# A change to a kernel

A Trainium2 kernel in raw Bass. Each change is traced through the code before it is run; then its result is given, and at the end why.

## The inputs

The reference program's inputs, by name, type and shape:

~~~text
x: float32 [8, 512, 512]
ctx_768: float32 [8, 512, 384]
L0_xattn_Wv: float32 [256, 512]
L0_xattn_bv: float32 [256]
L0_xattn_Wt: float32 [256, 384]
L0_xattn_bt: float32 [256]
L0_ffn_w1: float32 [2048, 512]
L0_ffn_conv_w: float32 [2048, 1, 3]
L0_ffn_conv_b: float32 [2048]
L0_ffn_w2: float32 [512, 2048]
L1_xattn_w_q: float32 [512, 512]
L1_xattn_b_q: float32 [512]
L1_xattn_w_k: float32 [384, 512]
L1_xattn_b_k: float32 [512]
L1_xattn_w_v: float32 [384, 512]
L1_xattn_b_v: float32 [512]
L1_xattn_w_o: float32 [512, 512]
L1_xattn_b_o: float32 [512]
L1_ffn_W_r: float32 [512, 512]
L1_ffn_W_k: float32 [512, 512]
L1_ffn_W_v: float32 [512, 512]
L1_ffn_mu_r: float32 [512]
L1_ffn_mu_k: float32 [512]
~~~

## The kernel

This version passes the check below. Parts that the changes do not touch are left out, as marked.

~~~python
from contextlib import ExitStack
import numpy as np
import concourse.bass as bass
from concourse import mybir
F32 = mybir.dt.float32
F16 = mybir.dt.float16
BF16 = mybir.dt.bfloat16
ALU = mybir.AluOpType
ACT = mybir.ActivationFunctionType
AX = mybir.AxisListType
P = 128
B, S, D = 8, 512, 512
DC, H0, F = 384, 256, 2048
NH, DH = 16, 32
TT = S // P
KD, KC, KH, KF = D // P, DC // P, H0 // P, F // P
NG = 4
# ... lines 18 to 20 left out
WS = 64.0
MROW = 3 * DH
MS = 64.0
class Tally:
    def __init__(self, sem, per, by=1, credited=None):
        self.sem, self.per, self.by = sem, per, by
        if credited is not None:
            credited.append(self)
    def count(self, b, k):
        return b * (self.per * self.by) + k * self.by + 1
    def wait(self, eng, b, k):
        n = self.count(b, k)
        if isinstance(n, int) and n <= 1:
            return
        eng.wait_ge(self.sem, n)
        if not isinstance(n, int) and eng.engine in (mybir.EngineType.Pool, mybir.EngineType.DVE, mybir.EngineType.SP):
            eng.nop(nofuse=True)
def program(nc, x_d, ctx_d, wv_d, bv_d, wt_d, bt_d, w1_d, cw_d, cb_d, w2_d,
            wq_d, bq_d, wk_d, bk_d, wvv_d, bvv_d, wo_d, bo_d, wr_d, wkk_d, wvo_d, mur_d, muk_d, out_d):
    with ExitStack() as ctx:
        X = ctx.enter_context(nc.sbuf_tensor("X", [P, B * TT * D], F32))
        ident = ctx.enter_context(nc.sbuf_tensor("ident", [P, P], F32))
        ones = ctx.enter_context(nc.sbuf_tensor("ones", [P, P], F32))
        mhalf = ctx.enter_context(nc.sbuf_tensor("mhalf", [P, TT], F32))
        banks = [ctx.enter_context(nc.psum_tensor(f"bank{i}", [P, 512], F32)) for i in range(8)]
        def tile(b, q):
            return X[:, bass.ds(b * (TT * D) + q * D, D)]
        wsum = ctx.enter_context(nc.sbuf_tensor("wsum", [P, 2 * B], F32))
        env = dict(nc=nc, wsum=wsum, X=X, ident=ident, ones=ones, mhalf=mhalf, banks=banks, tile=tile)
        with ExitStack() as ffn:
# ... lines 51 to 64 stand in the diff
    s_st, s_mv, s_ve, s_rstd, s_z, s_T = (tally(n, per) for n, per in
                                          (("st", TT), ("mv", TT), ("ve", 1), ("rstd", 1), ("z", TT), ("T", KD)))
    def stats(e, b, q):
# ... lines 68 to 70 left out
    def moments(e, b):
# ... lines 72 to 74 left out
    def normalise(e, b, tiles=range(TT)):
# ... lines 76 to 92 left out
    def chunk(e, b, c, bank, src=None):
# ... lines 94 to 96 left out
    def tensor(e, b, T, free, ready=None, src=None):
# ... lines 98 to 104 left out
def load_split(items, s_raw, s_hi, s_lo):
    def sync(e, which=range(len(items))):
        for n in which:
            src, stage, hi, lo = items[n]
            e.dma_start(stage.rearrange("p (c n) -> p c n", n=src.shape[2]), src).then_inc(s_raw[n], 16)
    def scalar(e, which=range(len(items))):
        for n in which:
            src, stage, hi, lo = items[n]
            e.wait_ge(s_raw[n], 16)
            e.activation(hi, stage, ACT.Copy, scale=WS).then_inc(s_hi, 1)
    def vector(e, which=range(len(items))):
        for n in which:
            src, stage, hi, lo = items[n]
            e.wait_ge(s_hi, n + 1)
            e.scalar_tensor_tensor(lo, stage, WS, hi, ALU.mult, ALU.subtract).then_inc(s_lo, 1)
    return sync, scalar, vector
# ... lines 121 to 123 left out
def cosine_attention(env, x_d, ctx_d, wv_d, bv_d, wt_d, bt_d, raw, w1_d, w2_d):
    nc, X, tile, banks, ident, ones = (env[k] for k in ("nc", "X", "tile", "banks", "ident", "ones"))
    with ExitStack() as ctx:
        sb = lambda n, shape, dt=F32: ctx.enter_context(nc.sbuf_tensor("a_" + n, shape, dt))
        sem = lambda n: ctx.enter_context(nc.semaphore("a_" + n))
        a = dict(st=sb("st", [P, TT, 6]), mv=sb("mv", [P, TT, 2]), ve=sb("ve", [P, TT]), rstd=sb("rstd", [P, TT]),
                 z=sb("z", [P, TT, D]))
        zh, zl = sb("zh", [P, KD, S], F16), sb("zl", [P, KD, S], F16)
        cf, ch, cl = sb("cf", [P, KC, S]), sb("ch", [P, KC, S], F16), sb("cl", [P, KC, S], F16)
        wvh, wvl = sb("wvh", [P, KD * H0], F16), sb("wvl", [P, KD * H0], F16)
# ... lines 134 to 141 left out
        T, PB, NT, NV, DB = banks[0:2] + banks[6:8], banks[2:4], banks[4], banks[5], banks[6:8] + banks[2:4]
        credited = []
        tally = lambda n, per, by=1: Tally(sem(n), per, by, credited)
        s_x, s_cf = tally("x", 1, 16), tally("cf", 1, 16)
        s_hi, s_lo, s_bias, s_const, s_ws = (sem(n) for n in ("hi", "lo", "bias", "const", "ws"))
        s_raw, s_next = [sem(f"raw{i}") for i in range(2)], [sem(f"next{i}") for i in range(2)]
        s_zh, s_zl = tally("zh", KD), tally("zl", KD)
# ... lines 149 to 155 left out
        stats, moments, normalise, ln_p, chunk, ln_t, s_T, s_z, s_rstd = norm_tools(env, a, sem, tally, s_x, parts=True)
        stage = pf[:, :, :].rearrange("p m s -> p (m s)")
        ws, wa, wvec = load_split([
# ... lines 159 to 184 left out
        def _(e):
# ... lines 186 to 200 left out
            def add(b):
# ... lines 202 to 212 left out
            def step(b, last):
                split(b, 0)
                split(b, 1)
                if not last:
                    ln_p(e, b + 1)
                    centre(b + 1)
                split(b, 2)
                split(b, 3)
                if not last:
                    context(b + 1)
                add(b)
            steps(e, step)
        @block.scalar
        def _(e):
            def high(b, c):
                s_proj.wait(e, b, 0)
                s_T.wait(e, b, c + 1)
                e.activation(zh[:, c, :], T[c][:, :], ACT.Copy).then_inc(s_zh.sem, 1)
# ... lines 231 to 269 left out
            def step(b, last):
                for i in range(2 * KH):
                    project(b, i)
                root_t(b)
                if not last:
                    context(b + 1)
                    normalised(b + 1, 0)
                    normalised(b + 1, 1)
                root_v(b)
                if not last:
                    normalised(b + 1, 2)
                    normalised(b + 1, 3)
                    for c in range(KD):
                        high(b + 1, c)
# ... lines 284 to 319 left out
            def step(b, last):
                if not last:
                    tokens(b + 1)
                weights(b)
                reciprocals(b)
                weight(b, 0)
                weight(b, 1)
                weigh(b, 0)
                weigh(b, 1)
                weight(b, 2)
                weight(b, 3)
                weigh(b, 2)
                weigh(b, 3)
                if not last:
                    for c in range(KD):
                        low(b + 1, c)
            steps(e, step)
        @block.tensor
        def _(e):
            e.wait_ge(s_const, 4)
            def project(b, i):
# ... lines 341 to 350 left out
                k, wh, wl, ih, il = (KD, wvh, wvl, zh, zl) if v else (KC, wth, wtl, ch, cl)
# ... lines 352 to 381 left out
            def transposed(b, c, prev=None):
                if c == 0:
                    s_z.wait(e, b, TT)
                if prev is not None and c < 2:
                    s_zl.wait(e, prev, c + 1)
                if prev is not None and c >= 2:
                    s_y.wait(e, prev, c - 1)
                chunk(e, b, c, T[c])
# ... lines 390 to 392 left out
            def step(b, last):
                for i in range(2 * KH):
                    project(b, i)
                norms_t(b)
                norms_v(b, (0, 1))
                dots(b, 0)
                norms_v(b, (2, 3))
                for q in range(1, TT):
                    dots(b, q)
                if not last:
                    for c in range(KD):
                        transposed(b + 1, c, b)
            steps(e, step)
def ternary_ffn(env, raw, w1_d, cw_d, cb_d, w2_d):
    nc, X, tile, banks, ident, ones = (env[k] for k in ("nc", "X", "tile", "banks", "ident", "ones"))
    with ExitStack() as ctx:
        sb = lambda n, shape, dt=F32: ctx.enter_context(nc.sbuf_tensor("f_" + n, shape, dt))
        sem = lambda n: ctx.enter_context(nc.semaphore("f_" + n))
        credited = []
        tally = lambda n, per, by=1: Tally(sem(n), per, by, credited)
# ... lines 413 to 417 left out
        NG, NQ = 8, 8
# ... lines 419 to 421 left out
        others = w2raw[:, NQ * S:].rearrange("p (j s i) -> p j s i", s=S, i=2)
        zhs, zls = sb("zh", [P, 2, KD, S], F16), sb("zl", [P, 2, KD, S], F16)
        zh = lambda odd, c: zhs[:, odd, c, :]
        zl = lambda odd, c: zls[:, odd, c, :]
# ... lines 426 to 429 left out
        part, top = sb("part", [P, S]), sb("top", [P, S])
# ... lines 431 to 436 left out
        GROUPS = ((0, NG), (NG, 14), (14, KF))
# ... lines 438 to 446 left out
        s_wd, s_ws, s_wp, s_wm, s_wt, s_wq, s_c = (sem(n) for n in ("wd", "ws", "wp", "wm", "wt", "wq", "c"))
        s_zh, s_zl = tally("zh", KD), tally("zl", KD)
# ... lines 449 to 455 left out
        s_l2, s_res = tally("l2", KF + TT - 1), tally("res", TT)
        s_tm = sem("tm")
        stats, moments, normalise, ln_p, chunk, ln_t, s_T, s_z, s_rstd = norm_tools(env, a, sem, tally, parts=True)
# ... lines 459 to 514 left out
            def step(b, odd, has_a, has_c, ahead, ahead2):
                for j in range(KF):
                    if has_c:
                        for r in in_step(lambda r: SCALED[r] - KF, j):
                            scaled(b - 2, odd, r)
                    if has_a:
                        for r in in_step(lambda r: SCALED[r], j):
                            scaled(b - 1, 1 - odd, r)
                    if ahead2 and j == 9:
                        ln_p(e, b + 2)
                        centre(b + 2)
                    tap(b, odd, j)
# ... lines 527 to 538 left out
        def _(e):
            def high(b, odd, c, bank):
                s_h.wait(e, b - 1, 0)
                s_T.wait(e, b, c + 1)
                e.activation(zh(odd, c), bank[:, :], ACT.Copy).then_inc(s_zh.sem, 1)
            def middle(b, odd, j):
                s_g.wait(e, b, j - NY + 1)
                s_h.wait(e, b, j + 1)
                e.activation(y[:, j % NY, :], hb(odd, j), ACT.Identity, bias=cb[:, j:j + 1],
                             scale=cwm[:, 3 * j + 1:3 * j + 2]).then_inc(s_y.sem, 1)
            def late(b, odd, j):
                s_c3.wait(e, b, j + 1 - NTP if odd or j >= NTP else min(j - 1, 0))
                e.activation(t[:, (j + odd) % NTP, 0:S - 1], hb(odd, j)[:, 1:S], ACT.Copy,
                             scale=cwm[:, 3 * j + 2:3 * j + 3]).then_inc(s_t.sem, 1)
# ... lines 553 to 644 left out
        def _(e):
# ... lines 646 to 689 left out
            def largest(b, odd, k):
                lo, hi = GROUPS[k]
# ... lines 692 to 802 left out
        def _(e):
# ... lines 804 to 840 left out
            def transposed(b, c, has_c):
                if c == 0:
                    s_r2.wait(e, b, TT)
                    s_s2b.wait(e, b - 1, 0)
                elif has_c:
                    s_res.wait(e, b - 3, c)
                chunk(e, b, c, zbank(c))
            def step(b, odd, has_a, has_c, ahead, ahead2):
                for j in range(KF):
                    linear1(b, odd, j)
                    if has_c:
                        for r in in_step(lambda r: SECOND[r] - KF, j):
                            linear2(b - 2, r)
                    if has_a:
                        for r in in_step(lambda r: SECOND[r], j):
                            linear2(b - 1, r, ahead)
                    if not has_a and j == 15:
                        e.wait_ge(s_wq, 2)
                        s_zl.wait(e, b + 1, 1)
                        for i in range(KF):
                            last = e.matmul(AB[:, :], ident16[:, :], w2q[:, i * D:(i + 1) * D],
                                            start=(i == 0), stop=(i == KF - 1))
                        last.then_inc(s_ws, 1)
                    if has_a and j == 4:
                        if not has_c:
                            e.wait_ge(s_wq, 3)
                        maxima(b - 1)
                    if has_a and j == 7:
                        spread(b - 1)
                    if ahead:
                        for c in in_step(lambda c: (10, 11, 12, 12)[c] if c < KD else -1, j):
                            transposed(b + 1, c, has_c)
# ... lines 873 to 886 left out
            s_res.wait(e, B - 1, 0)
            unshift()
            for r in range(KF):
                if r in TAIL_SHARED:
                    e.wait_ge(s_ga.sem, s_ga.count(B - 1, TAIL_SHARED.index(r) + 1))
# ... lines 892 to 912 stand in the diff
    with ExitStack() as ctx:
        sb = lambda n, shape, dt=F32: ctx.enter_context(nc.sbuf_tensor("s_" + n, shape, dt))
        sem = lambda n: ctx.enter_context(nc.semaphore("s_" + n))
        credited = []
        tally = lambda n, per, by=1: Tally(sem(n), per, by, credited)
# ... lines 918 to 937 stand in the diff
        s_cf = tally("cf", 1, 16)
        s_zh, s_zl, s_ch, s_cl = tally("zh", KD), tally("zl", KD), tally("ch", KC), tally("cl", 1)
        s_p, s_qkf, s_qkh, s_qkl = (tally(n, 2 * NG) for n in ("p", "qkf", "qkh", "qkl"))
        s_vp, s_V = tally("vp", NG), tally("V", NG)
        s_sh = [[tally(f"sh{n}{m}", NSH, 16) for n in "qk"] for m in range(NG)]
# ... lines 943 to 945 left out
        s_sc, s_ex, s_pv = tally("sc", 16 * NG), tally("ex", 16 * NG), tally("pv", 16 * NG)
        s_sum, s_dn, s_av = tally("sum", 4 * NG), tally("dn", 8 * NG), tally("av", NG)
# ... lines 948 to 954 stand in the diff
                                                          ("v", KC, wv_d, es, 0), ("o", KD, wo_d, es, KD * D))],
                                  s_raw, s_hi, s_lo)
        def group(b, m, ahead):
            return (b, m + ahead) if m + ahead < NG else (b + 1, m + ahead - NG)
        def steps(step, e, unrolled=False):
            def batch(b, first, last):
                for m in range(NG):
                    step(b, m, first, last)
# ... lines 963 to 973 left out
        def stack(e, b, m, w):
# ... lines 975 to 979 left out
            parts = ((qkh, qkh, qkl), (qkh, qkl, qkh))[w]
# ... lines 981 to 985 left out
        block = ctx.enter_context(nc.Block())
        @block.sync
        def _(e):
            def context(b):
                s_cl.wait(e, b, 0)
                e.dma_start(cf[:, :, :], (ctx_d[bass.ds(b * DC, DC), :]).rearrange("(c p) s -> p c s", p=P))\
                    .then_inc(s_cf.sem, 16)
            def step(b, m, first, last):
                proj = what(b, m, first, last)[0]
                if m == 0 and not last:
                    context(b + 1)
# ... lines 997 to 1002 stand in the diff
            context(0)
            ws(e, (1, 2, 3))
            for dst, src in ((bv, bv_d), (bo, bo_d)):
                e.dma_start(dst[:, :], src).then_inc(s_b, 16)
# ... lines 1007 to 1013 stand in the diff
            s_z.wait(e, 0, TT)
            e.memset(KA[MROW:MROW + 1, :, :, :], MS).then_inc(s_c, 1)
            e.wait_ge(s_c, 1)
            def context(b):
                s_ch.wait(e, b, KC)
                e.tensor_tensor(cl[:, :, :], cf[:, :, :], ch[:, :, :], ALU.subtract).then_inc(s_cl.sem, 1)
            def low(b, m, w):
                s_sh[(m - 1) % NG][w].wait(e, b, NSH if m else 0)
                s_qkh.wait(e, b, 2 * m + w + 1)
                e.tensor_tensor(qkl[:, w, :], qkf[:, :], qkh[:, w, :], ALU.subtract).then_inc(s_qkl.sem, 1)
            def summed(b, m, p, i):
                into, other = (E[:, s + 2 * i:s + 2 * i + 2, :] for s in SLOT[2 * p:2 * p + 2])
                s_pv.wait(e, b, 16 * m + 8 * p + 4)
                s_ex.wait(e, b, 16 * m + 8 * p + 4 + 2 * i + 2)
                e.tensor_tensor(into, into, other, ALU.add).then_inc(s_sum.sem, 1)
            def divided(b, m):
# ... lines 1030 to 1035 stand in the diff
                    if m == 2:
# ... lines 1037 to 1048 stand in the diff
                if div and m != 1:
                    divided(*div)
            context(0)
            e.wait_ge(s_b, 64)
            for m in range(2):
# ... lines 1054 to 1064 stand in the diff
                s_p.wait(e, b, -1)
                s_T.wait(e, b, c + 1)
                e.activation(zh[:, c, :], bank[:, :], ACT.Copy).then_inc(s_zh.sem, 1)
            def context(b, c):
                s_cf.wait(e, b, 1)
                s_vp.wait(e, b, 0)
                e.activation(ch[:, c, :], cf[:, c, :], ACT.Copy).then_inc(s_ch.sem, 1)
            def queries(b, m, w):
                s_qkl.wait(e, b, 2 * m + w)
                s_p.wait(e, b, 2 * m + w + 1)
                e.activation(qkf[:, :], (R6, R7)[w][:, :], ACT.Identity, bias=(bq, bk)[w][:, m:m + 1],
                             scale=1 / WS).then_inc(s_qkf.sem, 1)
# ... lines 1077 to 1099 left out
            def numerators(b, m):
                s_al.wait(e, b, m - 1)
                e.wait_ge(s_pv.sem, s_pv.count(b, 16 * (m + 1)))
                e.activation(AT[:, m % 2, :], NUM[:, :], ACT.Copy).then_inc(s_av.sem, 1)
            def divided(b, m):
                e.wait_ge(s_an.sem, s_an.count(b, m + 1))
# ... lines 1106 to 1108 left out
                e.activation(ath[:, m, :], AT[:, m % 2, :], ACT.Copy).then_inc(s_ah.sem, 1)
            def rows(b, m):
                s_mT.wait(e, b, m + 1)
                s_md[(m - 1) % NG].wait(e, b, 1 if m else 0)
                e.activation(mrow[:, :], MX[0][0:4, :], ACT.Copy, scale=-1.0 / MS).then_inc(s_mrow.sem, 1)
# ... lines 1114 to 1119 stand in the diff
                    for c in range(KC):
                        context(b + 1, c)
                if proj:
                    queries(*proj, 0)
                if div and N_UNIT[m] < 0:
                    numerators(*div)
# ... lines 1126 to 1134 stand in the diff
                        queries(*proj, 1)
                    if proj and u == min(V_UNITS[m][-1] + 1, UNITS - 1):
                        values(*proj)
# ... lines 1138 to 1141 left out
            wa(e, (0,))
            high(0, 0, R7)
            high(0, 1, R6)
            for c in range(KC):
# ... lines 1146 to 1156 left out
            wa(e, (3,))
# ... lines 1158 to 1160 left out
            e.wait_ge(s_lo, 4)
# ... lines 1162 to 1164 left out
            for q in range(TT):
                cols = slice(q * P, (q + 1) * P)
                e.wait_ge(s_an.sem, s_an.count(B - 1, NG) + q)
# ... lines 1168 to 1173 stand in the diff
                s_zh.wait(e, b, c + 1)
                e.tensor_tensor(zl[:, c, :], bank[:, :], zh[:, c, :], ALU.subtract)\
                    .then_inc(s_zl.sem, 1)
# ... lines 1177 to 1184 left out
            def divide(b, m):
                s_av.wait(e, b, m + 1)
                s_rc.wait(e, b, 4 * (m + 1))
                e.tensor_tensor(AT[:, m % 2, :], AT[:, m % 2, :], DEN[:, :], ALU.mult).then_inc(s_an.sem, 1)
            def residual(b, q, bank=R6):
                s_bo.wait(e, b, q + 1)
# ... lines 1191 to 1198 stand in the diff
                    for k in range(MAX_AHEAD):
                        maximum(*nxt, k)
                for u in range(UNITS):
                    if m == 1 and not first and u in RESIDUAL:
# ... lines 1203 to 1208 stand in the diff
                        for i in RC_UNITS[m].get(u, ()):
# ... lines 1210 to 1221 stand in the diff
            moments(e, 0)
            normalise(e, 0)
            wvec(e, (0,))
            for c in range(KD):
                low(0, c, (R7, R6)[c % 2])
            wvec(e, (1, 2))
            for k in range(UNITS):
                maximum(0, 0, k)
            wvec(e, (3,))
            steps(step, e)
            s_av.wait(e, B - 1, NG)
            for i in range(TT):
                cols = slice(i * P, (i + 1) * P)
# ... lines 1235 to 1242 stand in the diff
            def take(i):
                t, b, k = reader[i]
# ... lines 1245 to 1249 left out
            def queries(b, m, w, c):
                n, k, xh, xl = (("q", KD, zh, zl), ("k", KC, ch, cl))[w]
# ... lines 1252 to 1293 left out
            def attend(b, m, t):
                if t == 0:
                    s_av.wait(e, b, m)
                e.wait_ge(s_ex.sem, s_ex.count(b, 16 * m + 4 * t + 4))
# ... lines 1298 to 1300 left out
            def denominators(b, m, p):
                if p == 0:
                    s_an.wait(e, b, m)
                e.wait_ge(s_sum.sem, s_sum.count(b, 4 * m + 2 * p + 2))
# ... lines 1305 to 1316 stand in the diff
                        e.wait_ge(s_al.sem, s_al.count(b, NG) + q)
                    elif q == 0:
                        s_al.wait(e, b, NG)
                    take(i)
                    reader[i] = (s_res, b, q + 1)
                rows = lambda x: lambda c: x[:, c, q * P:(q + 1) * P]
                cols = lambda x: lambda c: x["o"][:, c * D:(c + 1) * D]
                last = product(banks[i][:, :], rows(ath), rows(atl), cols(wh), cols(wl), c, NG)
                if c == NG - 1:
                    last.then_inc(s_o.sem, 1)
            def step(b, m, first, last):
# ... lines 1328 to 1347 left out
                for u in range(UNITS):
                    if u == UNITS - 1 and nxt:
                        rows(*nxt)
# ... lines 1351 to 1358 stand in the diff
                        for q, c in OUTPUT.get(u, ()):
                            output(b - 1, q, c)
                    if proj and u in V_UNITS[m]:
                        values(*proj, V_UNITS[m].index(u))
                    if div and u == DN_LATE:
                        denominators(*div, 1)
                    if u in PV_UNIT:
                        attend(b, m, PV_UNIT.index(u))
            for c in range(KD):
                if c > 1:
                    s_zl.wait(e, 0, c - 1)
# ... lines 1370 to 1385 left out
            e.wait_ge(s_lo, 3)
# ... lines 1387 to 1389 left out
            e.wait_ge(s_lo, 4)
            steps(step, e)
            attend(B - 1, NG - 1, TT - 1)
            denominators(B - 1, NG - 1, 0)
            denominators(B - 1, NG - 1, 1)
# ... lines 1395 to 1401 stand in the diff
        sem = lambda n: ctx.enter_context(nc.semaphore("m_" + n))
        credited = []
# ... lines 1404 to 1436 stand in the diff
                s_out.wait(e, b, 0)
                e.dma_start(out_d[bass.ds(b, 1), :, :].rearrange("o (q p) d -> p (o q) d", p=P),
                            X[:, bass.ds(b * (TT * D), TT * D)].rearrange("p (q d) -> p q d", d=D))\
                    .then_inc(s_out.sem, 16)
            store(0)
            batches(e, 1, B, store)
# ... lines 1443 to 1451 stand in the diff
                    e.tensor_tensor(xl[:, i, :], xf[:, i % 3, :], xh[:, i, :], ALU.subtract).then_inc(s_xl.sem, 1)
            def squared(b):
                s_vp.wait(e, b, 0)
                for m in range(KD):
                    s_kh.wait(e, b, m + 1)
                    e.tensor_tensor(kl[:, m, :], kk[:, m % 3, :], kh[:, m, :], ALU.subtract).then_inc(s_kl.sem, 1)
            def step(b, last):
                if not last:
                    ln_p(e, b + 1)
# ... lines 1461 to 1468 stand in the diff
        @block.scalar
        def _(e):
            def transposed(b):
                s_xf.wait(e, b, 0)
                for c in range(KD):
                    s_T.wait(e, b, c + 1)
                    e.activation(zf[:, c, 1:S + 1], T[c % 2][:, :], ACT.Copy).then_inc(s_zf.sem, 1)
            def mix(b, i):
                if i < 2 * KD:
                    c = i % KD
                    s_zf.wait(e, b, c + 1)
                    s_xf.wait(e, b, max(i - 1, 0))
                    e.activation(part[:, i % 2, :], zf[:, c, 0:S], ACT.Copy, scale=omu[:, i:i + 1])\
                        .then_inc(s_part.sem, 1)
                if i:
                    if i == 1:
                        s_kp.wait(e, b, 0)
                    if i == KD + 1:
                        s_rp.wait(e, b, 0)
                    s_xf.wait(e, b, i)
                    e.activation(xh[:, i - 1, :], xf[:, (i - 1) % 3, :], ACT.Copy).then_inc(s_xh.sem, 1)
            def keys(b):
                s_vp.wait(e, b, 0)
                for m in range(KD):
                    s_kk.wait(e, b, max(m - 1, 0))
                    s_kp.wait(e, b, m + 1)
                    e.activation(kf[:, m % 2, :], KB[m % 2][:, :], ACT.Relu, scale=1 / WS).then_inc(s_kf.sem, 1)
# ... lines 1496 to 1499 left out
                    e.activation(kh[:, m, :], kk[:, m % 3, :], ACT.Copy).then_inc(s_kh.sem, 1)
            def gate(b, q):
# ... lines 1502 to 1511 stand in the diff
                    gate(b, q)
# ... lines 1513 to 1525 stand in the diff
        def _(e):
            def mix(b, i):
                c = i % KD
                s_part.wait(e, b, i + 1)
                s_xl.wait(e, b, max(i - 2, 0))
                e.scalar_tensor_tensor(xf[:, i % 3, :], zf[:, c, 1:S + 1], mu[:, i:i + 1], part[:, i % 2, :],
                                       ALU.mult, ALU.add).then_inc(s_xf.sem, 1)
            def gated(b, q):
                s_r.wait(e, b, q + 1)
                s_vp.wait(e, b, q + 1)
                s_x.wait(e, b, max(q - 1, 0))
                e.scalar_tensor_tensor(y[:, q % 2, :], VB[q % 2][:, :], 1 / WS, r[:, q, :], ALU.mult, ALU.mult)\
                    .then_inc(s_y.sem, 1)
# ... lines 1539 to 1547 stand in the diff
                    if not last:
# ... lines 1549 to 1562 stand in the diff
        def _(e):
            def product(bank, wide_h, wide_l, tall_h, tall_l, n):
# ... lines 1565 to 1569 left out
            def keys(b):
                for m in range(KD):
                    if m == 0:
                        s_xl.wait(e, b, KD)
# ... lines 1574 to 1577 left out
            def gates(b):
                for q in range(TT):
                    if q == 0:
                        s_xl.wait(e, b, 2 * KD)
                    s_r.wait(e, b, max(q - 1, 0))
                    rows = lambda x: lambda c: x[:, KD + c, q * P:(q + 1) * P]
                    product(RB[q % 2][:, :], rows(xh), rows(xl), lambda c: wh[1][:, c * D:(c + 1) * D],
                            lambda c: wl[1][:, c * D:(c + 1) * D], KD).then_inc(s_rp.sem, 1)
            def values(b):
                for q in range(TT):
# ... lines 1588 to 1591 left out
                    product(VB[q % 2][:, :], rows(kh), rows(kl), lambda c: wh[2][:, c * D:(c + 1) * D],
                            lambda c: wl[2][:, c * D:(c + 1) * D], KD).then_inc(s_vp.sem, 1)
            def step(b, last, first=False):
# ... lines 1595 to 1606 stand in the diff
def kernel(**inputs):
    import numpy as _np
# ... lines 1609 to 1612 left out
    col = lambda v: v.reshape(-1, P).T
    wide = lambda v: _np.broadcast_to(v, (P, v.shape[0]))
    laid = [
        ("x", g["x"].reshape(B * S, D)),
# ... lines 1617 to 1640 left out
~~~

## The check

Each version is built for the chip and then run in the instruction-level simulator with its race detector on. The run must end, and the outputs must be finite and agree with the reference within bounds. A version can fail by a data race, a semaphore race, a deadlock, NaN or inf, wrong values, a read of memory that it has not written, or a refusal by the build. The simulator fills memory that was never written with NaN and refuses most reads of bytes that still belong to an earlier tile.

## Change 1, to the kernel above

~~~diff
--- before.py
+++ after.py
@@ -51,14 +51,19 @@
             raw = [ffn.enter_context(nc.sbuf_tensor(n, [P, KD * F], F32)) for n in ("w1raw", "w2raw")]
             cosine_attention(env, x_d, ctx_d, wv_d, bv_d, wt_d, bt_d, raw, w1_d, w2_d)
             ternary_ffn(env, raw, w1_d, cw_d, cb_d, w2_d)
-        softmax_attention(env, ctx_d, wq_d, bq_d, wk_d, bk_d, wvv_d, bvv_d, wo_d, bo_d)
-        channel_mix(env, wr_d, wkk_d, wvo_d, mur_d, muk_d, out_d)
-def credit(nc, tallies):
+        with ExitStack() as both:
+            sm = lambda n, shape, dt=F32: both.enter_context(nc.sbuf_tensor("sm_" + n, shape, dt))
+            env.update(zz=sm("zz", [P, 2 * KD * (S + 1)], F16), cx=sm("cx", [P, 4 * KD * S], F16),
+                       wq=sm("wq", [P, 2 * KD * D], F16), wkv=sm("wkv", [P, 4 * KC * D], F16),
+                       mu=sm("mu", [P, 2 * KD]), omu=sm("omu", [P, 2 * KD]))
+            softmax_attention(env, ctx_d, wq_d, bq_d, wk_d, bk_d, wvv_d, bvv_d, wo_d, bo_d, wr_d, wkk_d, mur_d, muk_d)
+            channel_mix(env, wvo_d, out_d)
+def credit(nc, tallies, done=()):
     with nc.Block() as block:
         @block.sync
         def _(e):
             for t in tallies:
-                e.sem_inc(t.sem, 1)
+                e.sem_inc(t.sem, 1 + (t.per * t.by if t in done else 0))
 def norm_tools(env, a, sem, tally, load=None, parts=False):
     nc, X, tile = env["nc"], env["X"], env["tile"]
     st, mv, ve, rstd, z = a["st"], a["mv"], a["ve"], a["rstd"], a["z"]
@@ -892,21 +897,22 @@
                 else:
                     e.wait_ge(s_gq.sem, s_gq.count(B - 1, sum(i not in TAIL_SHARED for i in range(r + 1))))
                 products(r)
-def softmax_attention(env, ctx_d, wq_d, bq_d, wk_d, bk_d, wv_d, bv_d, wo_d, bo_d):
+def softmax_attention(env, ctx_d, wq_d, bq_d, wk_d, bk_d, wv_d, bv_d, wo_d, bo_d, wr_d, wkk_d, mur_d, muk_d):
     nc, X, tile, banks, ident, ones = (env[k] for k in ("nc", "X", "tile", "banks", "ident", "ones"))
     UNITS = 4 * TT
     NSH = 12
     SPARSE_K, SPARSE_V = (-1, 1, 3), (5, 7, 9, 12)
     K_UNITS = (SPARSE_K, (-1, 0, 1), (2, 3, 4), SPARSE_K)
     V_UNITS = (SPARSE_V, (12, 13, 14, 15), SPARSE_V, SPARSE_V)
-    T_UNITS, STATS_UNITS = (4, 6, 8, 11), (1, 3, 6, 10)
+    T_UNITS, STATS_UNITS = (4, 6, 8, 10), (1, 3, 6, 10)
     OUTPUT = {1: ((0, 0),), 2: ((0, 1),), 3: ((0, 2), (0, 3)), 5: ((1, 0),), 6: ((1, 1),), 7: ((1, 2), (1, 3)),
               9: ((2, 0),), 10: ((2, 1),), 11: ((2, 2), (2, 3)), 13: ((3, 0),), 14: ((3, 1),), 15: ((3, 2), (3, 3))}
     RESIDUAL = {4: 0, 8: 1, 12: 2}
     A_UNIT, A_LATE = UNITS - 1, 6
+    MIX_UNITS, XF_UNITS = (2, 4, 8, 10, 13), (3, 5, 9, 11)
     N_UNIT = (-1, -1, 3, -1)
     LATE_RC = {10: (0,), 14: (1, 2, 3)}
-    RC_UNITS, AN_UNIT = ({14: (0, 1, 2, 3)}, {8: (0,), 10: (1,), 12: (2,), 13: (3,)}, LATE_RC, LATE_RC), 14
+    RC_UNITS, AN_UNIT = ({14: (0, 1, 2, 3)}, {7: (0,), 9: (1,), 12: (2,), 13: (3,)}, LATE_RC, LATE_RC), 14
     SLOT = (0, 4, 8, 4)
     MAX_AHEAD = 2
     PV_UNIT, DN_LATE = (6, 10, 14), 6
@@ -918,20 +924,30 @@
         z = sb("z", [P, TT, D])
         a = dict(st=sb("st", [P, TT, 6]), mv=sb("mv", [P, TT, 2]), ve=sb("ve", [P, TT]), rstd=sb("rstd", [P, TT]),
                  z=z)
-        zh, zl = sb("zh", [P, KD, S], F16), sb("zl", [P, KD, S], F16)
-        cf, ch, cl = sb("cf", [P, KC, S]), sb("ch", [P, KC, S], F16), sb("cl", [P, KC, S], F16)
-        wh, wl = {}, {}
-        for n, k in (("q", KD), ("k", KC), ("v", KC), ("o", KD)):
-            wh[n], wl[n] = sb(f"w{n}h", [P, k * D], F16), sb(f"w{n}l", [P, k * D], F16)
+        zz, cx, wq, wkv, mu, omu = (env[k] for k in ("zz", "cx", "wq", "wkv", "mu", "omu"))
+        rows_of = lambda x, lo, hi: x[:, lo * S:hi * S].rearrange("p (c s) -> p c s", s=S)
+        zh, zl = rows_of(zz, 0, KD), rows_of(zz, KD, 2 * KD)
+        cf = cx[:, 0:2 * KC * S].bitcast(F32).rearrange("p (c s) -> p c s", s=S)
+        ch, cl = rows_of(cx, 2 * KC, 3 * KC), rows_of(cx, 3 * KC, 4 * KC)
+        qkh, qkl = rows_of(cx, 4 * KC, 4 * KC + 2), rows_of(cx, 4 * KC + 2, 4 * KC + 4)
+        part_w = lambda x, k, i: x[:, i * k * D:(i + 1) * k * D]
+        wh = dict(q=part_w(wq, KD, 0), k=part_w(wkv, KC, 0), v=part_w(wkv, KC, 2), o=sb("woh", [P, KD * D], F16)[:, :])
+        wl = dict(q=part_w(wq, KD, 1), k=part_w(wkv, KC, 1), v=part_w(wkv, KC, 3), o=sb("wol", [P, KD * D], F16)[:, :])
         bq, bk, bv, bo = sb("bq", [P, NG]), sb("bk", [P, NG]), sb("bv", [P, NG]), sb("bo", [P, D])
         qkf = sb("qkf", [P, S])
-        qkh, qkl = sb("qkh", [P, 2, S], F16), sb("qkl", [P, 2, S], F16)
         QA, KA = sb("QA", [P, NG, 4, S], F16), sb("KA", [P, NG, 4, S], F16)
         V = sb("V", [P, NG, TT, 4 * DH])
         mx, mrow = sb("mx", [P, TT, 4]), sb("mrow", [4, S], F16)
         E = sb("E", [P, 12, S])
         AT = sb("AT", [P, 2, S])
         ath, atl = sb("ath", [P, NG, S], F16), sb("atl", [P, NG, S], F16)
+        zf = zz[:, :].bitcast(F32).rearrange("p (c s) -> p c s", s=S + 1)
+        xh, xl = rows_of(cx, 0, 2 * KD), rows_of(cx, 2 * KD, 4 * KD)
+        flat = lambda x: x.rearrange("p m h s -> p (m h s)").bitcast(F32)
+        raw_k, raw_r = flat(QA[:, 0:2, :, :]), flat(QA[:, 2:4, :, :])
+        part = [flat(KA[:, 0:1, :, :])[:, k * S:(k + 1) * S] for k in range(2)]
+        xf = [flat(KA[:, 1:2, :, :])[:, k * S:(k + 1) * S] for k in range(2)] + [qkf[:, :]]
+        mixed_h = [(wq[:, 0:KD * D], wq[:, KD * D:]), (wkv[:, 0:KD * D], wkv[:, KD * D:2 * KD * D])]
         SC, MX, NUM, DEN, R6, R7 = banks[0:2], banks[2:4], banks[4], banks[5], banks[6], banks[7]
         s_hi, s_lo, s_b, s_c = (sem(n) for n in ("hi", "lo", "b", "c"))
         s_raw = [sem(f"raw{i}") for i in range(4)]
@@ -948,7 +964,9 @@
         s_rc, s_an = tally("rc", 4 * NG), tally("an", NG)
         s_ab, s_ah, s_al = (tally(n, NG) for n in ("ab", "ah", "al"))
         s_o, s_res, s_bo = tally("o", TT), tally("res", TT), tally("bo", TT)
-        stats, moments, normalise, ln_p, chunk, ln_t, s_T, s_z, s_rstd = norm_tools(env, a, sem, tally, parts=True)
+        s_part, s_xf, s_xh, s_xl = (tally(n, 2 * KD) for n in ("part", "xf", "xh", "xl"))
+        norm_env = dict(env, tile=lambda b, q: tile(0 if isinstance(b, int) and b == B else b, q))
+        stats, moments, normalise, ln_p, chunk, ln_t, s_T, s_z, s_rstd = norm_tools(norm_env, a, sem, tally, parts=True)
         qs, es = QA[:, :, :, :].rearrange("p m h s -> p (m h s)").bitcast(F32), E[:, :, :].rearrange("p u s -> p (u s)")
         ws, wa, wvec = load_split([(d.rearrange("(c p) n -> p c n", p=P), st[:, o:o + k * D], wh[n][:, :], wl[n][:, :])
                                    for n, k, d, st, o in (("q", KD, wq_d, qs, 0), ("k", KC, wk_d, qs, KD * D),
@@ -997,6 +1015,10 @@
                 if proj:
                     stack(e, *proj, 0)
                     stack(e, *proj, 1)
+                if last and m == 2:
+                    e.wait_ge(s_sc.sem, s_sc.count(b, 16 * 2))
+                    e.dma_start(raw_k.rearrange("p (c n) -> p c n", n=D), wkk_d.rearrange("(c p) n -> p c n", p=P))\
+                        .then_inc(s_raw[0], 16)
             for dst, src in ((bq, bq_d), (bk, bk_d)):
                 e.dma_start(dst[:, :], src).then_inc(s_b, 16)
             ws(e, (0,))
@@ -1007,7 +1029,12 @@
             stack(e, 0, 0, 0)
             stack(e, 0, 1, 0)
             stack(e, 0, 1, 1)
+            e.dma_start(mu[:, 0:KD], muk_d).then_inc(s_raw[2], 16)
+            e.dma_start(mu[:, KD:2 * KD], mur_d).then_inc(s_raw[2], 16)
             steps(step, e)
+            e.wait_ge(s_sc.sem, s_sc.count(B - 1, 16 * NG))
+            e.dma_start(raw_r.rearrange("p (c n) -> p c n", n=D), wr_d.rearrange("(c p) n -> p c n", p=P))\
+                .then_inc(s_raw[1], 16)
         @block.gpsimd
         def _(e):
             ln_p(e, 0)
@@ -1030,6 +1057,12 @@
                 s_o.wait(e, b, 0)
                 s_ah.wait(e, b, m + 1)
                 e.tensor_tensor(atl[:, m, :], AT[:, m % 2, :], ath[:, m, :], ALU.subtract).then_inc(s_al.sem, 1)
+            def mixed(i):
+                s_vp.wait(e, B - 1, NG)
+                for w in range(2):
+                    s_sh[NG - 1][w].wait(e, B - 1, NSH)
+                s_xh.wait(e, 0, i + 1)
+                e.tensor_tensor(xl[:, i, :], xf[i % 3], xh[:, i, :], ALU.subtract).then_inc(s_xl.sem, 1)
             def step(b, m, first, last):
                 proj, nxt, div = what(b, m, first, last)
                 if proj:
@@ -1037,12 +1070,20 @@
                         context(b + 1)
                     low(*proj, 0)
                     low(*proj, 1)
+                if last and m == 1:
+                    s_p.wait(e, b, 2 * NG - 1)
+                    e.memset(zf[:, :, 0:1], 0.0).then_inc(s_c, 1)
+                    e.wait_ge(s_raw[2], 48)
+                    e.tensor_scalar(omu[:, :], mu[:, :], -1.0, 1.0, ALU.mult, ALU.add).then_inc(s_c, 1)
                 summed(b, m, 0, 0)
                 summed(b, m, 0, 1)
+                if last and m == 3:
+                    mixed(0)
+                    mixed(1)
                 if m == 2:
                     divided(b, 0)
                 e.tensor_tensor(tile(b, m), tile(b, m), bo[:, :], ALU.add).then_inc(s_bo.sem, 1)
-                if m == 0 and not last:
+                if m == 0:
                     ln_p(e, b + 1)
                 summed(b, m, 1, 0)
                 summed(b, m, 1, 1)
@@ -1054,11 +1095,15 @@
                 low(0, m, 0)
                 low(0, m, 1)
             steps(step, e)
+            mixed(2)
+            mixed(3)
             for q in range(TT):
                 e.wait_ge(s_ah.sem, s_ah.count(B - 1, NG) + q)
                 cols = slice(q * P, (q + 1) * P)
                 e.tensor_tensor(atl[:, NG - 1, cols], AT[:, 1, cols], ath[:, NG - 1, cols], ALU.subtract)\
                     .then_inc(s_al.sem, 1)
+            for i in range(KD, 2 * KD):
+                mixed(i)
         @block.scalar
         def _(e):
             def high(b, c, bank):
@@ -1114,6 +1159,23 @@
                 e.wait_ge(s_mrow.sem, s_mrow.count(b, m + 1))
                 s_sc.wait(e, b, 16 * (m + 1) - 16 * NG)
                 e.dma_start(QA[MROW:MROW + 1, m, :, :], mrow[0:4, :]).then_inc(s_md[m].sem, 16)
+            def shifted(c):
+                s_p.wait(e, B - 1, 2 * NG - 1)
+                s_T.wait(e, B, c + 1)
+                e.activation(zf[:, c, 1:S + 1], R7[:, :], ACT.Copy).then_inc(s_zh.sem, 1)
+            def mix(i):
+                if i < 2 * KD:
+                    c = i % KD
+                    if i == 0:
+                        e.wait_ge(s_sc.sem, s_sc.count(B - 1, 16 * 2))
+                        e.wait_ge(s_c, 3)
+                        s_vp.wait(e, B - 1, NG)
+                    s_zh.wait(e, B, c + 1)
+                    s_xf.wait(e, 0, max(i - 1, 0))
+                    e.activation(part[i % 2], zf[:, c, 0:S], ACT.Copy, scale=omu[:, i:i + 1]).then_inc(s_part.sem, 1)
+                if i:
+                    s_xf.wait(e, 0, i)
+                    e.activation(xh[:, i - 1, :], xf[(i - 1) % 3], ACT.Copy).then_inc(s_xh.sem, 1)
             def step(b, m, first, last):
                 proj, nxt, div = what(b, m, first, last)
                 if m == 2 and not last:
@@ -1126,9 +1188,14 @@
                 for u in range(UNITS):
                     if u == UNITS - 1 and nxt:
                         rows(*nxt)
-                    if m == 1 and not last and u - 1 in T_UNITS:
-                        high(b + 1, T_UNITS.index(u - 1), R7)
+                    if m == 1 and u - 1 in T_UNITS:
+                        if last:
+                            shifted(T_UNITS.index(u - 1))
+                        else:
+                            high(b + 1, T_UNITS.index(u - 1), R7)
                     exponential(b, m, u)
+                    if last and m == 3 and u in MIX_UNITS:
+                        mix(MIX_UNITS.index(u))
                     if div and u == N_UNIT[m]:
                         numerators(*div)
                     if proj and u == K_UNITS[m][-1] + 1:
@@ -1168,6 +1235,12 @@
                 e.activation(AT[:, 1, cols], AT[:, 1, cols], ACT.Identity, bias=bv[:, NG - 1:NG]).then_inc(s_ab.sem, 1)
                 e.wait_ge(s_ab.sem, s_ab.count(B - 1, NG) + q)
                 e.activation(ath[:, NG - 1, cols], AT[:, 1, cols], ACT.Copy).then_inc(s_ah.sem, 1)
+            for i in range(KD + 1, 2 * KD + 1):
+                mix(i)
+            e.wait_ge(s_raw[1], 32)
+            s_p.wait(e, B - 1, 2 * NG)
+            s_vp.wait(e, B - 1, NG)
+            e.activation(mixed_h[1][0], raw_r, ACT.Copy, scale=WS).then_inc(s_hi, 1)
         @block.vector
         def _(e):
             def low(b, c, bank):
@@ -1191,8 +1264,17 @@
                 s_o.wait(e, b, q + 1)
                 e.scalar_tensor_tensor(tile(b, q), bank[:, :], 1 / WS, tile(b, q), ALU.mult, ALU.add)\
                     .then_inc(s_res.sem, 1)
+            def mix(i):
+                s_part.wait(e, 0, i + 1)
+                s_xl.wait(e, 0, max(i - 2, 0))
+                if i == 2:
+                    s_qkl.wait(e, B - 1, 2 * NG)
+                e.scalar_tensor_tensor(xf[i % 3], zf[:, i % KD, 1:S + 1], mu[:, i:i + 1], part[i % 2],
+                                       ALU.mult, ALU.add).then_inc(s_xf.sem, 1)
             def step(b, m, first, last):
                 proj, nxt, div = what(b, m, first, last)
+                if last and m == 0:
+                    s_res.wait(e, 1, 0)
                 if m == 2 and not first:
                     residual(b - 1, TT - 1)
                 if nxt:
@@ -1203,6 +1285,16 @@
                         residual(b - 1, RESIDUAL[u])
                     if m == 1 and not last and u - 1 in T_UNITS:
                         low(b + 1, T_UNITS.index(u - 1), R7)
+                    if last and m == 3:
+                        if u == 1:
+                            e.wait_ge(s_raw[0], 32)
+                            s_p.wait(e, b, 2 * NG - 1)
+                            e.tensor_scalar(mixed_h[0][0], raw_k, WS, None, ALU.mult).then_inc(s_lo, 1)
+                            e.wait_ge(s_lo, 5)
+                            e.scalar_tensor_tensor(mixed_h[0][1], raw_k, WS, mixed_h[0][0], ALU.mult, ALU.subtract)\
+                                .then_inc(s_lo, 1)
+                        if u in XF_UNITS:
+                            mix(XF_UNITS.index(u))
                     if nxt and u + MAX_AHEAD < UNITS:
                         maximum(*nxt, u + MAX_AHEAD)
                     if div:
@@ -1210,12 +1302,12 @@
                             reciprocals(*div, i)
                     if div and u == AN_UNIT:
                         divide(*div)
-                    if m == 0 and not last:
+                    if m == 0:
                         if u in STATS_UNITS:
                             stats(e, b + 1, STATS_UNITS.index(u))
                         if u == STATS_UNITS[-1]:
                             moments(e, b + 1)
-                    if m == 1 and not last and u < TT:
+                    if m == 1 and u < TT:
                         normalise(e, b + 1, (u,))
             for q in range(TT):
                 stats(e, 0, q)
@@ -1235,8 +1327,16 @@
                 reciprocals(B - 1, NG - 1, i)
                 e.wait_ge(s_rc.sem, s_rc.count(B - 1, 4 * (NG - 1) + i + 1))
                 e.tensor_tensor(AT[:, 1, cols], AT[:, 1, cols], DEN[:, cols], ALU.mult).then_inc(s_an.sem, 1)
+            mix(KD)
             for q in range(TT):
+                if q:
+                    mix(KD + q)
                 residual(B - 1, q, (R6, R7)[q % 2])
+                if q == TT - 1:
+                    e.wait_ge(s_hi, 5)
+                    s_p.wait(e, B - 1, 2 * NG)
+                    e.scalar_tensor_tensor(mixed_h[1][1], raw_r, WS, mixed_h[1][0], ALU.mult, ALU.subtract)\
+                        .then_inc(s_lo, 1)
         @block.tensor
         def _(e):
             reader = {}
@@ -1305,12 +1405,12 @@
                 for h in range(4):
                     e.matmul(DEN[h * DH:(h + 1) * DH, :], ones[:, 0:DH], E[:, SLOT[2 * p] + h, :], start=(p == 0), stop=(p == 1))\
                         .then_inc(s_dn.sem, 1)
-            def transposed(b, c):
+            def transposed(b, c, end=False):
                 if c == 0:
                     s_z.wait(e, b, TT)
                 take(7)
                 chunk(e, b, c, R7)
-                reader[7] = (s_zl, b, c + 1)
+                reader[7] = (s_zh if end else s_zl, b, c + 1)
             def output(b, q, c, i=6, end=False):
                 if c == 0:
                     if end:
@@ -1351,8 +1451,8 @@
                     score(b, m, u)
                     if nxt and u + MAX_AHEAD < UNITS:
                         maximum(*nxt, u + MAX_AHEAD)
-                    if m == 1 and not last and u in T_UNITS:
-                        transposed(b + 1, T_UNITS.index(u))
+                    if m == 1 and u in T_UNITS:
+                        transposed(b + 1, T_UNITS.index(u), last)
                     if proj and u in K_UNITS[m]:
                         queries(*proj, 1, K_UNITS[m].index(u))
                     if m == 1 and not first:
@@ -1395,7 +1495,7 @@
             for q in range(TT):
                 for c in range(NG):
                     output(B - 1, q, c, 6 + q % 2, True)
-def channel_mix(env, wr_d, wkk_d, wvo_d, mur_d, muk_d, out_d):
+def channel_mix(env, wvo_d, out_d):
     nc, X, tile, banks, ident = (env[k] for k in ("nc", "X", "tile", "banks", "ident"))
     with ExitStack() as ctx:
         sb = lambda n, shape, dt=F32: ctx.enter_context(nc.sbuf_tensor("m_" + n, shape, dt))
@@ -1404,33 +1504,31 @@
         tally = lambda n, per, by=1: Tally(sem(n), per, by, credited)
         a = dict(st=sb("st", [P, TT, 6]), mv=sb("mv", [P, TT, 2]), ve=sb("ve", [P, TT]), rstd=sb("rstd", [P, TT]),
                  z=sb("z", [P, TT, D]))
-        stage = sb("stage", [P, 3, KD * D])
-        zf = sb("zf", [P, KD, S + 1])
-        mu, omu = sb("mu", [P, 2 * KD]), sb("omu", [P, 2 * KD])
+        zz, cx, wq, wkv, mu, omu = (env[k] for k in ("zz", "cx", "wq", "wkv", "mu", "omu"))
+        stage = sb("stage", [P, KD * D])
+        zf = zz[:, :].bitcast(F32).rearrange("p (c s) -> p c s", s=S + 1)
         part, xf = sb("part", [P, 2, S]), sb("xf", [P, 3, S])
-        xh, xl = sb("xh", [P, 2 * KD, S], F16), sb("xl", [P, 2 * KD, S], F16)
+        xh, xl = (cx[:, k * 2 * KD * S:(k + 1) * 2 * KD * S].rearrange("p (c s) -> p c s", s=S) for k in range(2))
         kf, kk = sb("kf", [P, 2, S]), sb("kk", [P, 3, S])
         kh, kl = sb("kh", [P, KD, S], F16), sb("kl", [P, KD, S], F16)
         r, y = sb("r", [P, TT, D]), sb("y", [P, 2, D])
-        wh = [sb(f"wh{i}", [P, KD * D], F16) for i in range(3)]
-        wl = [sb(f"wl{i}", [P, KD * D], F16) for i in range(3)]
+        wh = [wq[:, 0:KD * D], wkv[:, 0:KD * D], sb("wvh", [P, KD * D], F16)[:, :]]
+        wl = [wq[:, KD * D:], wkv[:, KD * D:2 * KD * D], sb("wvl", [P, KD * D], F16)[:, :]]
         T, KB, RB, VB = banks[0:2], banks[2:4], banks[4:6], banks[6:8]
-        s_hi, s_lo, s_mu, s_c = (sem(n) for n in ("hi", "lo", "mu", "c"))
-        s_raw = [sem(f"raw{i}") for i in range(3)]
+        s_hi, s_lo = sem("hi"), sem("lo")
+        s_raw = [sem("raw")]
         s_zf = tally("zf", KD)
         s_part, s_xf, s_xh, s_xl = (tally(n, 2 * KD) for n in ("part", "xf", "xh", "xl"))
         s_kp, s_kf, s_kk, s_kh, s_kl = (tally(n, KD) for n in ("kp", "kf", "kk", "kh", "kl"))
         s_rp, s_r, s_vp, s_y, s_x = (tally(n, TT) for n in ("rp", "r", "vp", "y", "x"))
         s_out = tally("out", 1, 16)
+        others = len(credited)
         ln_v, ln_p, ln_t, s_T, s_z = norm_tools(env, a, sem, tally)
-        ws, wa, wvec = load_split([(d.rearrange("(c p) n -> p c n", p=P), stage[:, i, :], wh[i][:, :], wl[i][:, :])
-                                   for i, d in enumerate((wkk_d, wr_d, wvo_d))], s_raw, s_hi, s_lo)
-        credit(nc, credited)
+        ws, wa, wvec = load_split([(wvo_d.rearrange("(c p) n -> p c n", p=P), stage[:, :], wh[2], wl[2])], s_raw, s_hi, s_lo)
+        credit(nc, credited, [s_zf, s_part, s_xf, s_xh, s_xl, *credited[others:]])
         block = ctx.enter_context(nc.Block())
         @block.sync
         def _(e):
-            e.dma_start(mu[:, 0:KD], muk_d).then_inc(s_mu, 16)
-            e.dma_start(mu[:, KD:2 * KD], mur_d).then_inc(s_mu, 16)
             ws(e)
             def store(b):
                 s_x.wait(e, b, TT)
@@ -1443,9 +1541,6 @@
             s_out.wait(e, B, 0)
         @block.gpsimd
         def _(e):
-            e.memset(zf[:, :, 0:1], 0.0).then_inc(s_c, 1)
-            e.wait_ge(s_mu, 32)
-            e.tensor_scalar(omu[:, :], mu[:, :], -1.0, 1.0, ALU.mult, ALU.add).then_inc(s_c, 1)
             def mixed(b):
                 for i in range(2 * KD):
                     s_xh.wait(e, b, i + 1)
@@ -1461,8 +1556,6 @@
                 squared(b)
                 if not last:
                     mixed(b + 1)
-            ln_p(e, 0)
-            mixed(0)
             step(0, False)
             batches(e, 1, B - 1, lambda b: step(b, False))
             step(B - 1, True)
@@ -1502,10 +1595,12 @@
                 s_y.wait(e, b, 0)
                 s_rp.wait(e, b, q + 1)
                 e.activation(r[:, q, :], RB[q % 2][:, :], ACT.Sigmoid, scale=1 / WS).then_inc(s_r.sem, 1)
-            def step(b, last):
+            def step(b, last, first=False):
                 keys(b)
                 if not last:
                     transposed(b + 1)
+                if first:
+                    wa(e)
                 for q in range(TT):
                     if not last:
                         mix(b + 1, q)
@@ -1513,13 +1608,7 @@
                 if not last:
                     for i in range(TT, 2 * KD + 1):
                         mix(b + 1, i)
-            e.wait_ge(s_c, 2)
-            wa(e, (0,))
-            transposed(0)
-            for i in range(2 * KD + 1):
-                mix(0, i)
-            wa(e, (1, 2))
-            step(0, False)
+            step(0, False, True)
             batches(e, 1, B - 1, lambda b: step(b, False))
             step(B - 1, True)
         @block.vector
@@ -1539,9 +1628,11 @@
             def add(b, q):
                 s_y.wait(e, b, q + 1)
                 e.tensor_tensor(tile(b, q), tile(b, q), y[:, q % 2, :], ALU.add).then_inc(s_x.sem, 1)
-            def step(b, last):
+            def step(b, last, first=False):
                 if not last:
                     ln_v(e, b + 1)
+                    if first:
+                        wvec(e)
                     for i in range(KD):
                         mix(b + 1, i)
                 for q in range(TT):
@@ -1549,14 +1640,7 @@
                         mix(b + 1, KD + q)
                     gated(b, q)
                     add(b, q)
-            ln_v(e, 0)
-            e.wait_ge(s_mu, 32)
-            e.wait_ge(s_c, 2)
-            wvec(e, (0,))
-            for i in range(2 * KD):
-                mix(0, i)
-            wvec(e, (1, 2))
-            step(0, False)
+            step(0, False, True)
             batches(e, 1, B - 1, lambda b: step(b, False))
             step(B - 1, True)
         @block.tensor
@@ -1595,12 +1679,10 @@
                 keys(b)
                 if not last:
                     ln_t(e, b + 1, T, s_zf)
+                gates(b)
                 if first:
-                    e.wait_ge(s_lo, 3)
-                gates(b)
+                    e.wait_ge(s_lo, 1)
                 values(b)
-            ln_t(e, 0, T, s_zf)
-            e.wait_ge(s_lo, 1)
             step(0, False, True)
             batches(e, 1, B - 1, lambda b: step(b, False))
             step(B - 1, True)
~~~

### Trace

1. Hunks in order.
- Shared `zz`, `cx`, `wq`, `wkv`, `mu`, `omu` span both last stages. `credit` adds `per*by` for tallies in `done`.
- Softmax: `T_UNITS` 11→10, `RC_UNITS[1]` 8,10→7,9, new `MIX_UNITS`/`XF_UNITS`. Old buffers become views. `zf`, `xh`, `xl`, `raw_k`, `raw_r`, `part`, `xf` and `mixed_h` alias them. New tallies part/xf/xh/xl, and `norm_env` maps b == B to tile 0.
- Sync: DMAs for `mu`, wkk and wr. Pool: `mixed`, zero column, `omu`. Scalar: `shifted`, `mix`, hi of wr. Vector: `mix`, wkk split, lo of wr, norm of batch B. Tensor: `transposed(B, ...)` into R7.
- channel_mix: batch 0 prologue removed, only wvo loaded.

2. View sizes. `zz` holds 2·4·513 = 4104 f16 = 2052 f32 = 4·513, as `zf` needs; zh and zl use 4096. `cx` has 16 rows of S: cf 0–5, ch 6–8, cl 9–11, qkh 12–13, qkl 14–15; xh is 0–7 and xl 8–15. `QA[:, 0:2]` is 4096 f16 = 2048 f32 = KD*D. `KA[:, 0:1]` gives 1024 f32 = two rows. wkv is 6144 f16; the wr halves take 0–4096, over k hi, k lo and most of v hi.

3. Space in softmax, bytes per partition. X and constants 65536+512+512+16+64 = 66640. Shared 8208+16384+8192+12288+64 = 45136. z 8192, st/mv/ve/rstd about 160, qkf 2048, QA+KA 32768, V 8192, mx 64, mrow 1024, E 24576, AT 4096, ath+atl 8192, wo pair 8192, biases 2096. Sum about 211376, against about 208 KiB. The old set was about 80 bytes smaller (16 for zz, 64 for mu/omu), so it fits. channel_mix loses 16 KiB of stage.

4. Who still reads zh/zl when `zf` is written? Reads end with the query product of group 3. Both `shifted` and the memset wait `s_p.wait(..., 2 * NG - 1)`, count 7 of 8, which is m=3, w=0. The memset takes column 0 and `shifted` columns 1..512, so they are disjoint.

5. R7 in last m=1. K of group 3 uses units −1, 0, 1; transposes run at 4, 6, 8, 10. `take(7)` waits the recorded reader, now `(s_zh, B, c+1)`, incremented by `shifted` at units 5, 7, 9, 11. V units start at 12. `s_zh` count at B is 32+c+2, after 33 from earlier batches: consistent.

6. Normalisation of "batch B". Stats run on tile 0 in last m=0. Were its residuals done? `s_res.wait(e, 1, 0)` is count 5, all of batch 0; each residual waited `s_bo`. `ln_p` now runs for m == 0 always, and `normalise` is at m=1, u<4. The steps helper is partly left out; the test of `b == B` needs a Python int, and the existing `isinstance(n, int)` test and `last` branches are consistent with that.

7. `part`/`xf` over KA groups 0 and 1. Scalar `mix(0)` waits sc count 32 in the last batch, hence all scores of groups 0 and 1; Vector follows `s_part`. `xf[2]` is qkf: `s_qkl.wait(e, B - 1, 2 * NG)` at i=2 covers its last read by the low subtraction.

8. `xh` over cf and ch: `s_vp.wait(e, B - 1, NG)` means the last V product has read ch and cl. `xl` over ch[2], cl, qkh, qkl: Pool also waits both `s_sh[NG - 1][w]` at NSH, so the last stacking DMAs have landed. Earlier stack reads precede reuse of qkh/qkl.

9. Ring reuse. Vector i=3 overwrites xf[0] after xl≥1, and xl[0] follows xh[0], so both readers are done. Scalar i=2 overwrites part[0] after xf≥1. For i=7, xl≥5 frees xf[1], last used by i=4. Closed.

10. Cycle in last m=3? Scalar mix(0) u2, mix(1) u4 (needs xf≥1, Vector u3), mix(2) u8 (xf≥2, Vector u5), mix(3) u10 (xf≥3, Vector u9), mix(4) u13 (xf≥4, Vector u11). Vector u11 needs part≥4 (Scalar u10) and xl≥1. Pool reaches mixed(0) after the first sums, which need exponentials up to 7 and the attend at Tensor unit 6; mixed(1) needs xh≥2 at Scalar u8. E slots 4–7 for units 12–15 need those first sums and the attend at Tensor unit 10. Vector's reciprocal at u10 needs denominators of group 2, issued at Tensor unit 6. No cycle.

11. Tail. Vector mix(4) needs part≥5 and xl≥2, both earlier. Pool mixed(2), mixed(3) need xh≥3 and 4, given by u13. Then atl slices free outputs. Vector mix(5) needs part≥6, from Scalar after its four slices, whose `s_an` increments precede. mix(7) needs xl≥5, Pool's mixed(4) after atl. Scalar mix(8) waits xf 8 before hi of wr; Vector waits `s_hi` 5 after its last mix. It drains.

12. Weights. wkk lands in QA groups 0–1 after sc 32; `s_raw[0]` reaches 32. wq is written after the last query product, and `e.wait_ge(s_lo, 5)` separates hi from lo on Vector. wr lands after all scores; wkv is written after `s_p` 2·NG and `s_vp` NG. Hi/lo order matches `wh[0]`, `wl[0]`, `wh[1]`, `wl[1]` in channel_mix.

13. `s_raw[2]` carries the v load (16) and two mu DMAs; Pool's 48 needs all three. Could a mu increment meet Scalar's wait for 16? The mu DMAs are issued after `stack(e, 0, 1, 1)`, which depends on K queries of group 1 on Scalar. Where `wa` for item 2 stands is in left-out lines; the printed Vector line `wvec(e, (1, 2))` takes it with item 1, needed for K. This cannot be closed entirely and is no shown fault. `s_c`: KA memset 1, zero column 2, omu 3, matching `wait_ge(s_c, 3)`.

14. Moved units at m=1: reciprocal at Vector u7 needs Tensor's denominators at unit 6. Tensor's unit 6 needs low(c=0) at Vector u5 and the earlier maximum; nothing at u7. No cycle.

15. channel_mix credits. zf gets 1+4 = 5 = count(1,0); part/xf/xh/xl get 9 = count(1,0); norm tallies gain their `per`. keys(0) waits xl count 5 ≤ 9, gates(0) 9 ≤ 9. Removed waits: `s_mu`, `s_c`, and `s_lo` for wkk/wr, all now completed in the earlier Block. wvo: Tensor waits `s_lo` 1 after gates; Scalar `wa` comes before the first gate, after transposed(1), whose norm Vector issued before `wvec`. No loop. xh of batch 1 still waits `s_kp.wait(1, 0)` and `s_rp.wait(1, 0)`.

16. Operands: new work uses SBUF only on Pool, and PSUM R7 only on Scalar and Tensor. The two-input Vector operations start on partition 0.

17. Weighing: no printed line fails. The riskiest new access is `xl` over qkh/qkl and ch/cl, closed by the `s_sh` and `s_vp` waits in `mixed`. The remaining doubt is `s_raw[2]` sharing and unseen helper lines. The forecast is a pass.

Verdict before the run: it passes the check (chance of passing: 79 in 100).

### Result

The version passed the check.

## Why change 1 passed

A near version deadlocked:

~~~text
DeadlockException: Deadlock detected!
simulate(): machine quiescent with 7 timeline(s) still parked — deadlock:
  Core 0: ACT waits for DVE, DVE waits for ACT.
  The program has branches, so an instruction said to be still to come may never run.
  Core 0: ACT is stuck at I-10383 (Activation, kernel.py:1180): s_xf (Sem227) is 8 and must be >= 9. DVE I-11671 (TensorScalarPtr, kernel.py:1274) would add 1, but comes 3 instructions after I-11667, where DVE is stuck.
  Core 0: DVE is stuck at I-11667 (EventSemaphore, just before kernel.py:1340): s_mhi (Sem222) is 0 and must be >= 1. ACT I-10387 (Activation, kernel.py:1245) would add 1, but comes 2 instructions after I-10383, where ACT is stuck.
[cut]
~~~

From that version to this one (the hunks that bear on the fault; 6 others are left out):

~~~diff
--- before.py
+++ after.py
@@ -1240,8 +1238,8 @@
             for i in range(KD + 1, 2 * KD + 1):
                 mix(i)
-            e.wait_ge(s_mraw[1], 16)
+            e.wait_ge(s_raw[1], 32)
             s_p.wait(e, B - 1, 2 * NG)
             s_vp.wait(e, B - 1, NG)
-            e.activation(mixed_h[1][0], raw_r, ACT.Copy, scale=WS).then_inc(s_mhi, 1)
+            e.activation(mixed_h[1][0], raw_r, ACT.Copy, scale=WS).then_inc(s_hi, 1)
         @block.vector
         def _(e):
@@ -1335,9 +1333,9 @@
                     mix(KD + q)
                 residual(B - 1, q, (R6, R7)[q % 2])
-                if q == 2:
-                    e.wait_ge(s_mhi, 1)
+                if q == TT - 1:
+                    e.wait_ge(s_hi, 5)
                     s_p.wait(e, B - 1, 2 * NG)
                     e.scalar_tensor_tensor(mixed_h[1][1], raw_r, WS, mixed_h[1][0], ALU.mult, ALU.subtract)\
-                        .then_inc(s_mlo, 1)
+                        .then_inc(s_lo, 1)
         @block.tensor
         def _(e):
~~~

The easiest place to break is the tail of `softmax_attention`, where Scalar and Vector feed each other in queue order. Scalar runs `mix(5)` to `mix(8)` and only then makes the wr high half. Its `mix(8)` waits `s_xf.wait(e, 0, i)`, value 9: one credit plus Vector's eight mixes, `mix(0)` to `mix(7)`. Vector runs `mix(KD)` before the tail loop and `mix(KD + q)` at the head of each later trip, so `mix(7)` comes at q = 3.

The passing code makes the low half under `if q == TT - 1:`, after `mix(7)`. Scalar's wait can therefore be met, and `e.wait_ge(s_hi, 5)` follows: four loads plus wr.

The near version waited under `if q == 2:`, after `mix(6)`. Its message shows exactly that. `s_xf` is 8 and must be 9, with the missing add 3 instructions behind Vector's stop. `s_mhi` is 0 and must be 1, with its add 2 instructions behind Scalar's stop. Each in-order engine held the other's increment behind its own wait. That rule comes from the message and the printed order.

The new waits on shared semaphores match the increments due before them: `s_raw[0]` and `s_raw[1]` 32, `s_raw[2]` 48, `s_c` 3, and `s_lo` 5, which is four loads plus the wkk high half. `s_lo` then goes on to 7 with the two low halves. The alias waits in `mix` and `mixed` also hold in the simulator. A chip execution is not run.

The trace in hindsight. The forecast was right. Step 11 decided it: it places Scalar's high half after `mix(8)` and Vector's `s_hi` wait "after its last mix", which is the order the near version broke. Step 17 names the `xl` overlay as riskiest instead; that access is closed by the waits it cites, though the near run failed elsewhere.



The result settles, for the simulator, step 13's doubt over mu increments sharing `s_raw[2]`; the place of Scalar's load for item 2 is left out. Step 6 rested partly on the left-out `steps` helper when it took b as a Python integer in the last batch.

To carry over. When work is appended to two in-order engine tails that feed each other, place each new wait against the instruction that the other engine must still receive, and run the last trips by hand with semaphore values.
